# A change to a kernel

A Trainium2 kernel in Tile for eight cores. Each change is traced through the code before it is run; then its result is given, and at the end why.

## The inputs

From the reference program:

~~~python
kernel_name = 'mk_xattn_seq_d2_seqx_r8_a01c1d'
~~~

The reference program's inputs, by name, type and shape, before any split over the cores:

~~~text
x: bfloat16 [2, 512, 128]
ctx_768: bfloat16 [2, 154, 96]
L0_xattn_Wq: bfloat16 [128, 128]
L0_xattn_bq: bfloat16 [128]
L0_xattn_Wk: bfloat16 [96, 128]
L0_xattn_bk: bfloat16 [128]
L0_xattn_Wv: bfloat16 [96, 128]
L0_xattn_bv: bfloat16 [128]
L0_xattn_Wo: bfloat16 [128, 128]
L0_xattn_bo: bfloat16 [128]
L0_xattn_ln_g: bfloat16 [128]
L0_xattn_ln_b: bfloat16 [128]
L0_xattn_W1: bfloat16 [128, 512]
L0_xattn_b1: bfloat16 [512]
L0_xattn_W2: bfloat16 [512, 128]
L0_xattn_b2: bfloat16 [128]
L1_xattn_Wq1: bfloat16 [128, 1024]
L1_xattn_Wk1: bfloat16 [128, 1024]
L1_xattn_Wv1: bfloat16 [128, 1024]
L1_xattn_Wo1: bfloat16 [1024, 128]
L1_xattn_bo1: bfloat16 [128]
L1_xattn_Wq2: bfloat16 [128, 1024]
L1_xattn_Wk2: bfloat16 [96, 1024]
L1_xattn_Wv2: bfloat16 [96, 1024]
L1_xattn_Wo2: bfloat16 [1024, 128]
L1_xattn_bo2: bfloat16 [128]
L1_xattn_Wp: bfloat16 [128, 1024]
L1_xattn_bp: bfloat16 [1024]
L1_xattn_Wf: bfloat16 [512, 128]
L1_xattn_bf: bfloat16 [128]
L1_xattn_g1: bfloat16 [128]
L1_xattn_b1: bfloat16 [128]
L1_xattn_g2: bfloat16 [128]
L1_xattn_b2: bfloat16 [128]
L1_xattn_g3: bfloat16 [128]
L1_xattn_b3: bfloat16 [128]
~~~

## The kernel

This version passes the check below. Parts that the changes do not touch are left out, as marked.

~~~python
import numpy as np
import ml_dtypes
from concourse import mybir
import concourse.bass as bass
AF = mybir.ActivationFunctionType
OP = mybir.AluOpType
BF = mybir.dt.bfloat16
F32 = mybir.dt.float32
P = 128
SAFE_LO, SAFE_HI = 1e-30, 1e30
EXPSET = "natural_log_exp_and_others"
GELUSET = "gelu_and_others"
def input_shard_spec():
    return {
        "x": ("core_a", ("core_b", "hbm"), None),
        "ctx_768": ("core_a", None, None),
        "L1_xattn_Wq1": (None, ("core_a", "core_b", "hbm")),
        "L1_xattn_Wk1": (None, ("core_a", "core_b", "hbm")),
        "L1_xattn_Wq2": (None, ("core_b", "hbm")),
        "L1_xattn_Wk2": (None, ("core_b", "hbm")),
        "L1_xattn_Wv2": (None, ("core_b", "hbm")),
    }
def _consts():
    p = np.arange(P)
    bd = (p[:, None] // 32 == p[None, :] // 32).astype(np.float32)
    h = np.arange(16)
    live = (p[:, None] % 32 < 26)
    m0 = ((p[:, None] // 32 == h[None, :] // 4) & live).astype(np.float32)
    m2 = ((p[:, None] // 32 == h[None, :] % 4) & live).astype(np.float32)
    mj = ((p[:, None] // 8) % 4 == np.arange(4)[None, :]).astype(np.float32)
    hm = (p[:, None] // 8 == h[None, :]).astype(np.float32)
    return np.concatenate([bd, m0, m2, mj, hm], axis=1).astype(ml_dtypes.bfloat16)
def _ind4():
    ind4 = np.zeros((4, 4, P))
    for c in range(4):
        ind4[c, c] = 1
    return ind4.reshape(4, 512).astype(ml_dtypes.bfloat16)
def kernel(tc, ins, outs):
# ... lines 39 to 49 left out
    with (
# ... lines 51 to 55 left out
        tc.psum_pool(name="pm", bufs=2) as pm,
        tc.psum_pool(name="po", bufs=2) as po,
        tc.psum_pool(name="pss", bufs=2) as pss,
    ):
        def after(inst, first):
            tc.add_manual_dep(inst.ins, first.ins.name,
                              mybir.DependencyInfo(mybir.DependencyClass.NoSync, mybir.DependencyReason.DATA),
                              reason="order")
        def wt(name, shape, src, eng):
            t = wp.tile(shape, BF, name=name)
            last[0] = eng.dma_start(out=t[:], in_=src)
            if eng is nc.gpsimd:
                after(last[0], idi)
            return t
        last = [None]
        def row(src, n=1):
            return src[:].rearrange("(a f) -> a f", a=n)
        zero = wp.tile([P, 8], BF, name="zero")
        seen = wp.tile([P, 2, 8], BF, name="seen")
        nc.vector.memset(zero[:], 0.0)
        zf = wp.tile([P, P], BF, name="zf")
        nc.vector.memset(zf[:], 0.0)
        def fill(t, n, prev):
            for _ in range(n):
                if t.dtype == BF:
                    m = nc.tensor.transpose(t, zf[:], zf[:])
                else:
                    m = nc.tensor.matmul(t, lhsT=zf[:], rhs=zf[:], start=True, stop=True)
                if prev is not None:
                    after(m, prev)
            return m
        seent = pm.tile([P, P], F32, tag="m", name="seenp")
        seenp = seent[0:1, 0:1]
        sni = nc.tensor.matmul(seenp, lhsT=zero[:, 0:1], rhs=zero[:, bass.ds(slot0, 1)], start=True, stop=True)
        ident_t = wp.tile([P, P], BF, name="ident")
        nc.vector.memset(ident_t[:], 0.0)
        vlist = [("bq", L0), ("bv", L0), ("ln_g", L0), ("ln_b", L0),
                 ("g1", L1), ("b1", L1), ("g2", L1), ("b2", L1), ("g3", L1), ("b3", L1)]
        vc = wp.tile([P, len(vlist)], BF, name="vc")
        bqd = nc.gpsimd.dma_start(out=vc[:, 0:1], in_=L0("bq")[:].rearrange("(p a) -> p a", a=1))
        idi = nc.gpsimd.affine_select(out=ident_t[:], in_=ident_t[:], compare_op=OP.not_equal, fill=1.0, base=0,
                                      pattern=[[-1, P]], channel_multiplier=1)
        ident = ident_t[:]
        after(idi, bqd)
        mj16 = wp.tile([P, 4, 4], F32, name="mj16")
        nc.vector.memset(mj16[:], 1.0)
        for base, sign in ((0, -1), (7, 1)):
            sel = nc.gpsimd.affine_select(out=mj16[:], in_=mj16[:], compare_op=OP.is_ge, fill=0.0, base=base,
                                          pattern=[[8 * sign, 4], [32 * sign, 4]], channel_multiplier=-sign)
            after(sel, idi)
            idi = sel
        col = {(n, f is L0): i for i, (n, f) in enumerate(vlist)}
        rows = wp.tile([1, 5, P], BF, name="rows")
        rlist = [("bo", L0), ("b2", L0), ("bo1", L1), ("bo2", L1), ("bf", L1)]
        roff = {n: i for i, (n, f) in enumerate(rlist)}
        def vload(n, f, eng):
            i = col[(n, f is L0)]
            last[0] = eng.dma_start(out=vc[:, i:i + 1], in_=f(n)[:].rearrange("(p a) -> p a", a=1))
            if eng is nc.gpsimd:
                after(last[0], idi)
        def rload(n, f, eng):
            last[0] = eng.dma_start(out=rows[:, roff[n], :], in_=row(f(n)))
        sp, act, gp = nc.sync, nc.scalar, nc.gpsimd
        cx = wt("cx", [77, 2, 96], ins["ctx_768"][0].rearrange("(p two) f -> p two f", two=2), sp)
        x0 = wt("x0", [P, P], ins["x"][0], act)
        wk0 = wt("wk0", [96, P], L0("Wk")[:, :], sp)
        wq0 = wt("wq0", [P, P], L0("Wq")[:, :], act)
        cst = wt("cst", [P, 180], ctab[:, :], sp)
        tables = {"last": nc.scalar.preload_act_table_set(EXPSET)}
        after(tables["last"], last[0])
        wv0 = wt("wv0", [96, P], L0("Wv")[:, :], sp)
        wk2 = wt("wk2", [96, 256], L1("Wk2")[:, :], sp)
        wv2 = wt("wv2", [96, 256], L1("Wv2")[:, :], sp)
        vload("ln_b", L0, gp)
        b1r = wt("b1r", [4, P], row(L0("b1"), 4), gp)
        ind4 = wt("ind4", [4, 512], itab[:, :], gp)
        wo0 = wt("wo0", [P, P], L0("Wo")[:, :], gp)
        vload("bv", L0, gp)
        rload("bo", L0, gp)
        after(last[0], idi)
        vload("ln_g", L0, gp)
        gpl = last[0]
        vload("g1", L1, sp)
        wq2 = wt("wq2", [P, 256], L1("Wq2")[:, :], sp)
        wq1 = wt("wq1", [P, P], L1("Wq1")[:, :], sp)
        wk1 = wt("wk1", [P, P], L1("Wk1")[:, :], sp)
        w1 = wt("w1", [P, 512], L0("W1")[:, :], sp)
        rload("b2", L0, sp)
        w2 = wt("w2", [P, 4, P], L0("W2").rearrange("(c p) f -> p c f", p=P), sp)
        vload("b1", L1, sp)
        wv1 = wt("wv1", [P, 1024], L1("Wv1")[:, :], sp)
        wo1 = wt("wo1", [P, 8, P], L1("Wo1").rearrange("(c p) f -> p c f", p=P), sp)
        rload("bo1", L1, sp)
        vload("g2", L1, sp)
        vload("b2", L1, sp)
        wo2 = wt("wo2", [P, 8, P], L1("Wo2").rearrange("(c p) f -> p c f", p=P), sp)
        rload("bo2", L1, sp)
        vload("g3", L1, sp)
        vload("b3", L1, sp)
        wpp = wt("wpp", [P, 1024], L1("Wp")[:, :], sp)
        bpr = wt("bpr", [4, 2, P], L1("bp").rearrange("(a c f) -> c a f", a=2, c=4), sp)
        wf = wt("wf", [P, 4, P], L1("Wf").rearrange("(c p) f -> p c f", p=P), sp)
        rload("bf", L1, sp)
        bd = cst[:, 0:P]
        m0 = cst[:, 128:144]
        m2 = cst[:, 144:160]
        mj = cst[:, 160:164]
        hm = cst[:, 164:180]
        ones = wp.tile([1, P], BF, name="ones")
        onesc = wp.tile([P, 1], BF, name="onesc")
        nc.vector.memset(onesc[:], 1.0)
        nc.vector.memset(ones[:], 1.0)
        eps = wp.tile([P, 1], F32, name="eps")
        nc.vector.memset(eps[:], 1e-5)
        mhalf = wp.tile([P, 1], F32, name="mhalf")
        nc.vector.memset(mhalf[:], -0.5)
        v0m = ap.tile([P, 16, 9], BF, name="v0m")
        v0l = ap.tile([P, 16, 9], BF, name="v0l")
        vo = ap.tile([P, 16, 65], BF, name="vo")
        ctxT = ap.tile([96, 160], BF, name="ctxT")
        KM, KL, VM, VL, XW = 0, 512, 640, 900, 965
        xco = ap.tile([P, XW], BF, name="xco")
        vmo = xco[:, VM:VL].rearrange("p (h d) -> p h d", d=65)
        vlo = xco[:, VL:XW]
        nc.vector.memset(ctxT[:, 154:160], 0.0)
        nc.vector.memset(v0m[:, :, 8:9], 1.0)
        nc.vector.memset(vmo[:, :, 64:65], 1.0)
        nc.vector.memset(vlo[:, 64:65], 1.0)
        nc.vector.memset(vo[:, :, 64:65], 1.0)
        def misc(shape, dt=F32, nm="m"):
            return pm.tile(shape, dt, tag="m", name=nm)
        def rowbias(ps, n, start, stop):
            nc.tensor.matmul(ps, lhsT=ones[:, 0:ps.shape[0]], rhs=rows[:, roff[n], :], start=start, stop=stop)
        def c_(n, l0=False):
            i = col[(n, l0)]
            return vc[:, i:i + 1]
        nc.vector.tensor_copy(seen[:, 0, 0:1], zero[:, bass.ds(slotv, 1)])
        after(nc.gpsimd.tensor_copy(seen[:, 1, 0:1], zero[:, bass.ds(slotp, 1)]), gpl)
        fill(seent[:], 9, sni)
        tcx = misc([96, 2, 80], BF, nm="tcx")
        for i in range(2):
            tci = nc.tensor.transpose(tcx[:, i, 0:77], cx[:, i, :], ident[0:77, 0:77])
        nc.vector.tensor_copy(ctxT[:, 0:154].rearrange("p (a b) -> p a b", a=2), tcx[:, :, 0:77])
        tx = misc([P, P], BF, nm="tx")
        fill(tx[:], 1, tci)
        txi = nc.tensor.transpose(tx[:], x0[:], ident)
        xT = ap.tile([P, P], BF, name="xT")
        xti = nc.vector.tensor_copy(xT[:], tx[:])
        ctxl4 = ap.tile([96, 4, 32], BF, name="ctxl4")
        ctxL = ctxl4[:].rearrange("p a b -> p (a b)")
        kpm = [pss.tile([P, P], F32, tag="s", name="kpm") for _ in range(2)]
        kpl = po.tile([P, P], F32, tag="o", name="kpl")
        qps = po.tile([P, P], F32, tag="o", name="qps")
        fill(kpm[0][:], 1, txi)
        for t in kpm:
            kpi = nc.tensor.matmul(t[:], lhsT=wk0[:], rhs=ctxT[:, 0:128], start=True, stop=True)
        qpi = nc.tensor.matmul(qps[:], lhsT=wq0[:], rhs=xT[:], start=True, stop=True)
        after(qpi, kpi)
        kli = nc.tensor.matmul(kpl[:], lhsT=wk0[:], rhs=ctxT[:, 128:160].unsqueeze(1).broadcast_to([96, 4, 32]),
                               start=True, stop=True)
        after(kli, qpi)
        qpi = kli
        mjf = ap.tile([P, 4], F32, name="mjf")
        after(nc.vector.tensor_reduce(mjf[:], mj16[:], axis=mybir.AxisListType.X, op=OP.add), xti)
        kb = [ap.tile([P, 3, P], BF, name="kb0"), ap.tile([P, 1, P], BF, name="kb1")]
        kbi = nc.vector.tensor_tensor(kb[0][:], kpm[0][:].unsqueeze(1).broadcast_to([P, 3, P]),
                                      mjf[:, 0:3].unsqueeze(2).broadcast_to([P, 3, P]), op=OP.mult)
        nc.scalar.activation(kb[1][:, 0, :], kpm[1][:], AF.Copy, scale=mjf[:, 3:4])
        q0 = ap.tile([P, P], BF, name="q0")
        nc.scalar.activation(q0[:], qps[:], AF.Identity, bias=c_("bq", True))
        k0l = ap.tile([P, P], BF, name="k0l")
        k0l4 = ap.tile([P, 4, P], BF, name="k0l4")
        kli = nc.vector.tensor_tensor(k0l[:], kpl[:], bd, op=OP.mult)
        after(kli, kbi)
        kli = nc.vector.tensor_tensor(k0l4[:], k0l[:].unsqueeze(1).broadcast_to([P, 4, P]),
                                      mj.unsqueeze(2).broadcast_to([P, 4, P]), op=OP.mult)
        sc0 = float(8 ** -0.5)
        el = ap.tile([P, 512], BF, name="el")
        e0 = ap.tile([P, 4, 512], BF, name="e0")
        vps = misc([P, 2, P], nm="vps")
        fi = fill(vps[:, 0, :], 6, qpi)
        def scores0(gq, prev):
            s = pss.tile([P, 2, 4, P], F32, tag="s", name="s")
            for j in range(4):
                for u in range(2):
                    g = gq * 2 + u
                    lhsT = kb[0][32 * g:32 * g + 32, j, :] if j < 3 else kb[1][32 * g:32 * g + 32, 0, :]
                    s0i = nc.tensor.matmul(s[:, u, j, :], lhsT=lhsT, rhs=q0[32 * g:32 * g + 32, :],
                                           start=True, stop=True, tile_position=(32 * g, 0))
                    after(s0i, prev)
            tables["last"] = nc.scalar.activation(e0[:, 2 * gq:2 * gq + 2, :].rearrange("p u f -> p (u f)"),
                                                  s[:].rearrange("p u b f -> p (u b f)"), AF.Exp, scale=sc0)
            return s0i
        s0i = scores0(0, fi)
        sl = po.tile([P, 4, P], F32, tag="o", name="sl")
        s0i = fill(sl[:, 0, :], 3, s0i)
        for j in range(4):
            sli = nc.tensor.matmul(sl[:, j, :], lhsT=k0l4[:, j, :], rhs=q0[:], start=True, stop=True)
            after(sli, s0i)
        nc.scalar.activation(el[:], sl[:].rearrange("p a b -> p (a b)"), AF.Exp, scale=sc0)
        s0i = scores0(1, sli)
        for t, v in ((ctxl4[:], ctxT[:, 128:160].unsqueeze(1).broadcast_to([96, 4, 32])), (v0l[:, :, 8:9], m0.unsqueeze(2))):
            after(nc.vector.tensor_copy(t, v), kli)
        after(nc.tensor.matmul(vps[:, 0, :], lhsT=ctxT[:, 0:128], rhs=wv0[:], start=True, stop=True), sli)
        nc.tensor.matmul(vps[:, 1, :], lhsT=ctxL, rhs=wv0[:], start=True, stop=True)
        nc.vector.tensor_copy(v0m[:, :, 0:8], vps[:, 0, :].rearrange("p (h d) -> p h d", h=16))
        nc.vector.tensor_tensor(v0l[:, :, 0:8], vps[:, 1, :].rearrange("p (h d) -> p h d", h=16),
                                m0.unsqueeze(2).broadcast_to([P, 16, 8]), op=OP.mult)
        k2 = ap.tile([P, 2, 160], BF, name="k2")
        t = misc([P, 2, 160], nm="k2ps")
        for i in range(2):
            k2i = nc.tensor.matmul(t[:, i, :], lhsT=wk2[:, i * P:(i + 1) * P], rhs=ctxT[:], start=True, stop=True)
            after(k2i, s0i)
        nc.vector.tensor_copy(k2[:], t[:])
        t = misc([P, 2, 4, 64], nm="v2ps")
        v2p = [nc.tensor.matmul(t[:, 0], lhsT=ctxT[:, 0:128], rhs=wv2[:], start=True, stop=True),
               nc.tensor.matmul(t[:, 1], lhsT=ctxL, rhs=wv2[:], start=True, stop=True)]
        acts = [nc.scalar.copy(vmo[:, :, 0:64], t[:, 0])]
        for j in range(4):
            js = slice(32 * j, 32 * j + 32)
            acts.append(nc.scalar.copy(vlo[js, 0:64], t[js, 1, j, :]))
        wT = ap.tile([P, 4, P], BF, name="wT")
        def wturn(a, ws, pe=None, dve=None):
            t = misc([P, 2, P], BF, nm="wTp")
            for i, w in enumerate(ws):
                tr = nc.tensor.transpose(t[:, i, :], w, ident)
                if pe is not None:
                    after(tr, pe)
            ev = (nc.vector.tensor_copy if dve is not None else nc.scalar.copy)(wT[:, a:a + 2, :], t[:])
            if dve is None:
                acts.append(ev)
            if dve is not None:
                after(ev, dve)
            return tr
        wk1g = wp.tile([P, P], BF, name="wk1g")
        wki = nc.gpsimd.tensor_scalar(wk1g[:], wk1[:], scalar1=c_("g1"), scalar2=None, op0=OP.mult)
        after(wki, gpl)
        w1g = wp.tile([P, 512], BF, name="w1g")
        nc.gpsimd.tensor_scalar(w1g[:], w1[:], scalar1=c_("ln_g", True), scalar2=None, op0=OP.mult)
        wt2 = wturn(2, (wq2[:, 0:P], wq2[:, P:2 * P]))
        for a in acts:
            after(a, tables["last"])
            tables["last"] = a
        identf = wp.tile([P, P], F32, name="identf")
        after(nc.vector.tensor_copy(identf[:], ident), kli)
        o0 = po.tile([P, 16, 9], F32, tag="o", name="o0")
        fill(o0[:].rearrange("p a b -> p (a b)")[:, 0:P], 7, k2i)
        terms = [(e0, h, h) for h in range(8)] + [(el, j, slice(j, 16, 4)) for j in range(4)] + [(e0, h, h) for h in range(8, 16)]
        o0i = None
        for n, (t, k, h) in enumerate(terms):
            prev = o0i
            lhsT = el[:, k * P:(k + 1) * P] if t is el else e0[:, k // 4, (k % 4) * P:(k % 4 + 1) * P]
            o0i = nc.tensor.matmul(o0[:, h, :], lhsT=lhsT, rhs=(v0l if t is el else v0m)[:, h, :],
                                   start=(n == 0), stop=(n == len(terms) - 1), skip_group_check=True)
            if prev is not None:
                after(o0i, prev)
            if n == 11:
                after(v2p[0], o0i)
                after(v2p[1], v2p[0])
                after(wt2, v2p[1])
                o0i = wt2
        rall = ap.tile([P, 48, 1], F32, name="rall")
        r0 = rall[:, 0:16]
        nc.vector.reciprocal(r0, o0[:, :, 8:9])
        a0 = ap.tile([P, P], BF, name="a0")
        nc.vector.tensor_tensor(a0[:].rearrange("p (h d) -> p h d", h=16), o0[:, :, 0:8],
                                r0.broadcast_to([P, 16, 8]), op=OP.mult)
        hpst = [pss.tile([P, 8, P], F32, tag="s", name="hps") for _ in range(2)]
        hbi = o0i
        for hps, ks in zip(hpst, ((0, 1), (1, 4))):
            hb = [nc.tensor.matmul(hps[:, 0:ks[1] - ks[0], :], lhsT=b1r[:], rhs=ind4[:, P * ks[0]:P * ks[1]], start=True, stop=False,
                                   skip_group_check=True)]
            for k in range(*ks):
                hb.append(nc.tensor.matmul(hps[:, k - ks[0], :], lhsT=w1[:, k * P:(k + 1) * P], rhs=c_("ln_b", True).broadcast_to([P, P]),
                                           start=False, stop=False, skip_group_check=True))
            for m in hb[:2] if ks[0] == 0 else hb[:1]:
                after(m, hbi)
                hbi = m
        ta = misc([P, P], BF, nm="ta")
        tai = nc.tensor.transpose(ta[:], a0[:], ident)
        after(tai, hbi)
        aT = ap.tile([P, P], BF, name="aT")
        ati = nc.vector.tensor_scalar(aT[:], ta[:], scalar1=c_("bv", True), scalar2=None, op0=OP.add)
        ops = po.tile([P, P], F32, tag="o", name="ops")
        rbi = nc.tensor.matmul(ops[:], lhsT=ones[:], rhs=rows[:, roff["bo"], :], start=True, stop=False)
        after(rbi, tai)
        opi = nc.tensor.matmul(ops[:], lhsT=aT[:], rhs=wo0[:], start=False, stop=True)
        wturn(0, (wq1[:], wk1g[:]), tai, ati)
        dve_last, zti = [None], [None]
        hti, mvi, hni, tpi = [None], [None], [None], [None]
        def layernorm_T(src, gname, bname, l0, tag, then_gelu, keep=None, mid=None, tp=None, z=None, hold=None, root=None):
            st = dp.tile([P, 6], F32, name="st", tag="st")
            mv = dp.tile([P, 2], F32, name="mv", tag="mv")
            nc.vector.bn_stats(st[:], src)
            mvi[0] = nc.vector.bn_aggr(mv[:], st[:])
            lv = dp.tile([P, 1], F32, name="lv", tag="lv")
            rs = dp.tile([P, 1], F32, name="rs", tag="rs")
            if root is not None:
                dve_last[0] = nc.vector.tensor_scalar(lv[:], mv[:, 1:2], scalar1=1e-5, scalar2=None, op0=OP.add)
                root.tensor_tensor(rs[:], lv[:], mhalf[:], op=OP.pow)
            else:
                ln = nc.scalar.activation(lv[:], mv[:, 1:2], AF.Ln, bias=eps[:])
                ex = nc.scalar.activation(rs[:], lv[:], AF.Exp, scale=-0.5)
            if tables and root is None:
                after(ln, tables["last"])
                tables["last"] = ex
                if then_gelu:
                    tables["last"] = nc.scalar.preload_act_table_set(GELUSET)
                    after(tables["last"], ex)
            if keep is not None:
                kpi_ = nc.vector.tensor_copy(keep, src)
                after(kpi_, mvi[0] if root is None else dve_last[0])
                src = keep
                dve_last[0] = kpi_
            if mid is not None:
                mid()
            hn = dp.tile([P, P], BF, name="hn", tag="hn")
            if hold is not None:
                hold = dve_last[0]
            hni[0] = nc.vector.tensor_scalar(hn[:], src, scalar1=mv[:, 0:1], scalar2=rs[:], op0=OP.subtract, op1=OP.mult)
            if hold is not None:
                after(hni[0], hold)
            if tp is None:
                tp = misc([P, P], BF, nm="tp")
            tpi[0] = nc.tensor.transpose(tp[:], hn[:], ident)
            if z is not None:
                zti[0] = nc.vector.tensor_copy(z, tp[:])
                if gname is None:
                    hti[0] = zti[0]
                    return None
            hT = ap.tile([P, P], BF, name="hT" + tag)
            hti[0] = nc.vector.tensor_scalar(hT[:], tp[:], scalar1=c_(gname, l0), scalar2=c_(bname, l0),
                                             op0=OP.mult, op1=OP.add)
            return hT
        fps = po.tile([P, P], F32, tag="o", name="fps")
        xo = ap.tile([P, P], F32, name="xo")
        fpi = [None]
        def residual0():
            after(nc.vector.tensor_tensor(xo[:], ops[:], x0[:], op=OP.add), mvi[0])
            after(nc.tensor.matmul(fps[:], lhsT=ones[:], rhs=rows[:, roff["b2"], :], start=True, stop=False), mps_last[0])
            fpi[0] = nc.tensor.matmul(fps[:], lhsT=identf[:], rhs=xo[:], start=False, stop=False)
        mps, mps_last = [], [None]
        for u in range(2):
            t = misc([P, P], nm="mps")
            mpi = nc.tensor.matmul(t[:], lhsT=wT[64 * u:64 * u + 64, 0, :], rhs=wT[64 * u:64 * u + 64, 1, :],
                                   start=True, stop=True, tile_position=(64 * u, 0))
# ... lines 402 to 404 left out
        for m in hb[1:]:
            after(m, mpi)
            mpi = m
        fill(hpst[0][:, 4, :], 6, mpi)
        zT0 = ap.tile([P, P], BF, name="zT0")
        layernorm_T(ops[:], None, None, True, "0", True, None, residual0, None, zT0[:])
        mo = ap.tile([P, 2 * P], BF, name="mo")
        for u in range(2):
            after(nc.vector.tensor_copy(mo[:, u * P:(u + 1) * P], mps[u][:]), mvi[0])
        mall = ap.tile([P, 8, 2 * P], BF, name="mall")
# ... lines 415 to 418 left out
        tp1 = misc([P, P], BF, nm="tp")
        fill(tp1[:], 4, tpi[0])
        hg = ap.tile([P, 4, P], BF, name="hg")
        for k in range(4):
            hmm = nc.tensor.matmul(hpst[k > 0][:, k - (k > 0), :], lhsT=w1g[:, k * P:(k + 1) * P], rhs=zT0[:], start=False,
                                   stop=(k in (0, 3)), skip_group_check=True)
        for a, b in ((0, 1), (1, 3), (3, 4)):
            gl = nc.scalar.activation(hg[:, a:b, :], hpst[a > 0][:, a - (a > 0):b - (a > 0), :], AF.Gelu)
            after(gl, tables["last"])
            tables["last"] = gl
        tables["last"] = nc.scalar.preload_act_table_set(EXPSET)
        after(tables["last"], gl)
        fill(tp1[:], 5, hmm)
        for c in range(4):
            f4 = nc.tensor.matmul(fps[:], lhsT=hg[:, c, :], rhs=w2[:, c, :], start=False, stop=(c == 3))
        x1 = ap.tile([P, P], F32, name="x1")
        fill(tp1[:], 18, f4)
        zT = ap.tile([P, P], BF, name="zT")
        xnT = layernorm_T(fps[:], "g1", "b1", False, "1", False, x1[:], None, tp1, zT[:], root=nc.gpsimd)
        gT = ap.tile([P, 16, P], BF, name="gT")
        gmm = [None]
        def dchain(inst):
            if dve_last[0] is not None:
                after(inst, dve_last[0])
            dve_last[0] = inst
        def gproj(g):
            t = pm.tile([P, 4, P], F32, tag="m", name="gps") if g % 2 == 0 else po.tile([P, 4, P], F32, tag="o", name="gps")
            if g == 0:
                fill(t[:, 0, :], 5, tpi[0])
            for i in range(4):
                h = 4 * g + i
                gmm[0] = nc.tensor.matmul(t[:, i, :], lhsT=mall[:, h // 2, (h % 2) * P:(h % 2 + 1) * P], rhs=xnT[:],
                                          start=True, stop=True)
                after(gmm[0], smm[0])
            dchain(nc.vector.tensor_copy(gT[:, 4 * g:4 * g + 4, :], t[:]))
        def vproj(b):
            t = pm.tile([P, 8, 64], F32, tag="m", name="vp") if b == 0 else po.tile([P, 8, 64], F32, tag="o", name="vp")
            vpi = nc.tensor.matmul(t[:], lhsT=xnT[:], rhs=wv1[:, 512 * b:512 * b + 512], start=True, stop=True)
            after(vpi, gmm[0])
            smm[0] = vpi
            if b == 0:
                nc.scalar.copy(vo[:, 0:8, 0:64], t[:])
            else:
                dchain(nc.vector.tensor_copy(vo[:, 8:16, 0:64], t[:]))
        smm = [tpi[0]]
# ... lines 464 to 468 left out
        wpg = wp.tile([P, 1024], BF, name="wpg")
        dchain(nc.vector.tensor_scalar(wpg[:], wpp[:], scalar1=c_("g3"), scalar2=None, op0=OP.mult))
        xall = ap.tile([P, 8, P], BF, name="xall")
        va = [ap.tile([P, 8, 260], BF, name="va%d" % g) for g in range(4)]
        xka = ap.tile([P, 8, VM], BF, name="xka")
        xva = ap.tile([P, 8, XW - VM], BF, name="xva")
        own = [vo[:, 4 * g:4 * g + 4, :].rearrange("p a d -> p (a d)") for g in range(4)]
        xg = ap.tile([P, 8, P], BF, name="xg")
        cg = ap.tile([96, 8, 160], BF, name="cg")
        moves = [(xall, zT[:])] + list(zip(va, own)) + [(xka, xco[:, 0:VM]), (xva, xco[:, VM:XW]), (xg, x0[:]), (cg, ctxT[:])]
        vx = [ap.tile([P, 4, 260], BF, name="vx%d" % g) for g in range(4)]
        def take(g):
            dchain(nc.vector.tensor_copy(vx[g][:], va[g][:, bass.ds(slotv, 4), :]))
        cct = tc.collective(replica_groups=groups, shared_outs=[m[0][:] for m in moves], sems=len(moves) - 1)
        cc = cct.__enter__()
        def send(k):
            cc.remote_dma_broadcast_einops(moves[k][0][:], moves[k][1], remote_sem=cc.sems[min(k, 7)], repeat="R p f -> S p R f")
        def recv_(k):
            cc.wait_inc(cc.sems[k], 16, acquire=[moves[k][0][:]])
# ... lines 488 to 492 left out
        def xslot(c):
            return xall[:, bass.ds(slot0 + c, 1), :].rearrange("p a f -> p (a f)")
        on = ap.tile([P, 16, 64], BF, name="on")
        oT = ap.tile([P, 8, P], BF, name="oT")
        def vslot(c, g, i):
            return vx[g][:, c, 65 * i:65 * i + 65]
        pe_last = [None]
        def chain(inst):
            if pe_last[0] is not None:
                after(inst, pe_last[0])
            pe_last[0] = inst
        def achain(inst):
            after(inst, tables["last"])
            tables["last"] = inst
        def norm(ops_, g, base, on, late=None):
            r = rall[:, base + 4 * g:base + 4 * g + 4]
            dchain(nc.vector.reciprocal(r, ops_[:, :, 64:65]))
            if late is not None:
                late.append((ops_, r, g))
                return
            dchain(nc.vector.tensor_tensor(on[:, 4 * g:4 * g + 4, :], ops_[:, :, 0:64], r.broadcast_to([P, 4, 64]), op=OP.mult))
        def turn(g, on, oT, tag="m", n=0):
            t = {"m": pm, "s": pss, "o": po}[tag].tile([P, 2, P], BF, tag=tag, name="oTp") if isinstance(tag, str) else tag
            if n:
                pe_last[0] = fill(t[:, 0, :], n, pe_last[0])
            for i in range(2):
                chain(nc.tensor.transpose(t[:, i, :], on[:, 4 * g + 2 * i:4 * g + 2 * i + 2, :].rearrange("p a d -> p (a d)"), ident))
            return oT[:, 2 * g:2 * g + 2, :], t[:]
        def evac(d, s, eng):
            if eng == "d":
                dchain(nc.vector.tensor_copy(d, s))
            else:
                achain(nc.scalar.copy(d, s))
        def proj(g, oT, wo, y):
            for i in range(2):
                k = 2 * g + i
                chain(nc.tensor.matmul(y, lhsT=oT[:, k, :], rhs=wo[:, k, :], start=False, stop=(k == 7)))
# ... lines 530 to 532 left out
        def scores(k):
            n = len(groups_[k])
            s = pss.tile([P, 2, 512], F32, tag="s", name="s")
            if k == 0:
                fill(s[:, 0, 0:P], 2, smm[0])
            for u, (g, c) in enumerate(groups_[k]):
                smm[0] = nc.tensor.matmul(s[:, u, :], lhsT=xslot(c), rhs=gT[:, 4 * g:4 * g + 4, :].rearrange("p a b -> p (a b)"),
                                          start=True, stop=True)
                if pe_last[0] is not None:
                    chain(smm[0])
            e = ep.tile([P, 2, 512], BF, tag="e", name="e")
            tables["last"] = nc.scalar.activation(e[:, 0:n, :], s[:, 0:n, :], AF.Exp, scale=0.125)
            for u, cell in enumerate(groups_[k]):
                es[cell] = e[:, u, :]
        scores(0)
# ... lines 548 to 555 left out
        for u in range(2):
            t = pm.tile([P, 2, 160], F32, tag="m", name="kk") if u else po.tile([P, 2, 160], F32, tag="o", name="kk")
# ... lines 558 to 562 left out
            for lo, hi, n in ((KM, KL, P), (KL, VM, 32)):
                off = 0 if n == P else P
                dst = xco[:, lo:hi].rearrange("p (i u s) -> p u i s", i=2, u=2)[:, u]
                dchain(nc.vector.tensor_copy(dst, t[:, :, off:off + n]))
        send(5)
        recv_(3)
# ... lines 569 to 575 left out
        v2m = ap.tile([P, 4, 260], BF, name="v2m")
        kxm = [ap.tile([P, 512], BF, name="kxm%d" % c) for c in range(4)]
        kxl = ap.tile([P, 4, P], BF, name="kxl")
        v2l = [ap.tile([P, 2, 260], BF, name="v2l%d" % c) for c in range(2)]
        def kcopy(c, base, eng):
            return eng.tensor_copy(kxm[c][:], xka[:, bass.ds(base + c, 1), KM:KL].rearrange("p a f -> p (a f)"))
        for c in (2, 3):
            kcopy(c, slotp, nc.gpsimd)
        for c in range(2):
            v2i = nc.gpsimd.tensor_tensor(v2l[c][:].rearrange("p c (j d) -> p c j d", d=65),
                                          xva[:, bass.ds(slotp + 2 * c, 2), VL - VM:XW - VM].unsqueeze(2).broadcast_to([P, 2, 4, 65]),
                                          m2[:, 0:4].unsqueeze(1).unsqueeze(3).broadcast_to([P, 2, 4, 65]), op=OP.mult)
        okall = ap.tile([P, 8], F32, name="okall")
        after(nc.gpsimd.memset(okall[:], 0.0), v2i)
        y1 = None
        ogs = {}
        def norm_late():
            for o_, r_, g in late:
                dchain(nc.vector.tensor_tensor(on[:, 4 * g:4 * g + 4, :], o_[:, :, 0:64], r_.broadcast_to([P, 4, 64]), op=OP.mult))
        late = []
        def attend(*qs, **kw):
            for q in qs:
                g, c = cells[q]
                if c == 0:
                    ogs[g] = (pss if g == 3 else po).tile([P, 4, 65], F32, tag="s" if g == 3 else "o", name="og")
                og = ogs[g]
                for i in range(4):
                    chain(nc.tensor.matmul(og[:, i, :], lhsT=es[cells[q]][:, i * P:(i + 1) * P], rhs=vslot(c, g, i),
                                           start=(c == 0 and i == 0), stop=(c == 3 and i == 3), skip_group_check=True))
                if c == 3:
                    norm(og, g, 16, on, late if kw else None)
        scores(4)
        attend(0, 1, 2)
# ... lines 609 to 639 left out
        x2 = ap.tile([P, P], F32, name="x2")
        y2 = misc([P, P], nm="y2")
        sl2 = po.tile([P, 4, P], F32, tag="o", name="sl2")
        fill(sl2[:, 0, :], 10, pe_last[0])
        def residual2():
            chain(nc.tensor.matmul(y2[:], lhsT=ones[:], rhs=rows[:, roff["bo2"], :], start=True, stop=False))
            chain(nc.tensor.matmul(y2[:], lhsT=identf[:], rhs=x2[:], start=False, stop=False))
            fill(sl2[:, 0, :], 5, pe_last[0])
            dchain(nc.vector.tensor_copy(kxl[:], xka[:, bass.ds(slotv, 4), KL:VM]))
            dchain(kcopy(0, slotv, nc.vector))
# ... lines 650 to 655 left out
        on2 = ap.tile([P, 16, 64], BF, name="on2")
        oT2 = ap.tile([P, 8, P], BF, name="oT2")
        el2 = ap.tile([P, 3, P], BF, name="el2")
        e2 = []
        fill(sl2[:, 0, :], 5, tpi[0])
        for g in range(3):
            nc.tensor.matmul(sl2[:, g, :], lhsT=kxl[:, g, :], rhs=x2T[:], start=True, stop=True)
        tables["last"] = nc.scalar.activation(el2[:], sl2[:, 0:3, :], AF.Exp, scale=0.125)
        s = pss.tile([P, 8, P], F32, tag="s", name="s2")
        pe_last[0] = nc.tensor.matmul(s[:, 3, :], lhsT=kxl[:, 3, :], rhs=x2T[:], start=True, stop=True)
        for i in range(4):
            chain(nc.tensor.matmul(s[:, 4 + i, :], lhsT=kxm[0][:, i * P:i * P + P], rhs=x2T[:], start=True, stop=True))
        e = ep.tile([P, 5, P], BF, tag="e", name="e2")
        tables["last"] = nc.scalar.activation(e[:], s[:, 3:8, :], AF.Exp, scale=0.125)
        e2.append(e[:, 1:5, :])
        els = [el2[:, 0, :], el2[:, 1, :], el2[:, 2, :], e[:, 0, :]]
        def cross_scores(g):
            s = (pss, pss, po, pm)[g].tile([P, 4, P], F32, tag="ssom"[g], name="s2")
            for i in range(4):
                mm = nc.tensor.matmul(s[:, i, :], lhsT=kxm[g][:, i * P:i * P + P], rhs=x2T[:], start=True, stop=True)
                chain(mm)
            e = ep.tile([P, 4, P], BF, tag="e", name="e2")
            tables["last"] = nc.scalar.activation(e[:], s[:], AF.Exp, scale=0.125)
            e2.append(e[:])
        late.clear()
        def cross_unit(g, t=None):
            og = (pss, po)[g % 2].tile([P, 4, 65], F32, tag="so"[g % 2], name="og2")
            chain(nc.tensor.matmul(og[:], lhsT=els[g], rhs=v2l[g // 2][:, g % 2, :].rearrange("p (h d) -> p h d", d=65),
                                   start=True, stop=False, skip_group_check=True))
            if t is not None:
                pe_last[0] = fill(t, 2, pe_last[0])
            for i in range(4):
                chain(nc.tensor.matmul(og[:, i, :], lhsT=e2[g][:, i, :], rhs=v2m[:, g, 65 * i:65 * i + 65],
                                       start=False, stop=(i == 3), skip_group_check=True))
            norm(og, g, 32, on2, late if g > 1 else None)
        cross_scores(1)
        cross_scores(2)
# ... lines 693 to 697 left out
        def gbias(t, base, lo, hi):
            hst.append((t, base, lo, hi))
            chain(nc.tensor.matmul(t, lhsT=bpr[:, base // 4, :], rhs=ind4[:, P * lo:P * hi], start=True, stop=False))
            for c in range(lo, hi):
                k = base + c
                chain(nc.tensor.matmul(t[:, c - lo, :], lhsT=wpp[:, k * P:(k + 1) * P], rhs=c_("b3").broadcast_to([P, P]),
                                       start=False, stop=False))
        hgt = [pss.tile([P, 8, P], F32, tag="s", name="hgt")]
        cross_unit(3, hgt[0][:, 4, :])
        for o_, r_, g in late:
            dchain(nc.vector.tensor_tensor(on2[:, 4 * g:4 * g + 4, :], o_[:, :, 0:64], r_.broadcast_to([P, 4, 64]), op=OP.mult))
        evac(*turn(0, on2, oT2), "a")
        evac(*turn(1, on2, oT2, "o"), "a")
        gbias(hgt[0][:, 0:1, :], 4, 0, 1)
        pe_last[0] = fill(hgt[0][:, 4, :], 2, pe_last[0])
        evac(*turn(2, on2, oT2), "a")
        proj(0, oT2, wo2, y2[:])
        evac(*turn(3, on2, oT2, "s"), "d")
        proj(1, oT2, wo2, y2[:])
        pe_last[0] = fill(hgt[0][:, 4, :], 2, pe_last[0])
        proj(2, oT2, wo2, y2[:])
        proj(3, oT2, wo2, y2[:])
        x3 = ap.tile([P, P], F32, name="x3")
        hgt.append(pss.tile([P, 8, P], F32, tag="s", name="hgt"))
        hat = [po.tile([P, 4, P], F32, tag="o", name="hat") for _ in range(2)]
# ... lines 723 to 725 left out
        zT3 = ap.tile([P, P], BF, name="zT3")
        layernorm_T(y2[:], None, None, False, "3", True, x3[:], None, None, zT3[:])
        ok = ap.tile([P, 48], F32, name="ok")
        ok2 = ap.tile([P, 48], F32, name="ok2")
        okp = ap.tile([P, 1], F32, name="okp")
        rf = rall[:].rearrange("p a b -> p (a b)")
        nc.gpsimd.tensor_scalar(ok[:], rf, scalar1=SAFE_LO, scalar2=None, op0=OP.is_ge)
        nc.gpsimd.tensor_scalar(ok2[:], rf, scalar1=SAFE_HI, scalar2=None, op0=OP.is_le)
        nc.gpsimd.tensor_tensor(ok2[:], ok2[:], ok[:], op=OP.mult)
        okr = nc.vector.tensor_reduce(okp[:], ok2[:], axis=mybir.AxisListType.X, op=OP.min)
        after(okr, mvi[0])
        with tc.collective(replica_groups=groups, shared_outs=[okall[:]], sems=1) as cc:
            (recv,) = cc.sems
            cc.remote_dma_broadcast_einops(okall[:].unsqueeze(2), okp[:], remote_sem=recv, repeat="R p f -> S p R f")
            cc.wait_inc(recv, 16, acquire=[okall[:]])
        gg = ap.tile([P, 4, P], BF, name="gg")
        ag = ap.tile([P, 4, P], BF, name="ag")
        okb = ap.tile([P, 8], BF, name="okb")
# ... lines 744 to 748 left out
        x3h = ap.tile([P, 2, P], BF, name="x3h")
# ... lines 750 to 765 left out
        oki = ap.tile([1, 8], mybir.dt.int32, name="oki")
        okm = ap.tile([1, 1], mybir.dt.int32, name="okm")
# ... lines 768 to 770 left out
        for a, b, gt in ((0, 1, hst[0][0]), (1, 3, hst[1][0]), (3, 4, hst[3][0])):
            gl = nc.scalar.activation(gg[:, a:b, :], gt, AF.Gelu)
            after(gl, tables["last"])
            tables["last"] = gl
            agi = nc.vector.tensor_tensor(ag[:, a:b, :], hat[0][:, a:b, :], gg[:, a:b, :], op=OP.mult)
            for e in range(2):
                for c in range(a, b):
# ... lines 778 to 780 left out
        xf = ap.tile([64, 2 * P], BF, name="xf")
        nc.scalar.copy(xf[:, 0:P], y3[0][:])
        nc.scalar.copy(xf[:, P:2 * P], y3[1][:])
        every = ap.tile([64, 8, 2 * P], BF, name="every")
# ... lines 785 to 793 left out
        def fallback():
            ds = bass.ds
            X = mybir.AxisListType.X
            def ft(shape, name, dt=BF):
                return fp.tile(shape, dt, tag=name, name=name)
            def transposed(src, name, rows_=P, cols=P):
                t = misc([cols, rows_], BF, nm="ftp")
                nc.tensor.transpose(t[:], src, ident)
                o = ft([cols, rows_], name)
                nc.vector.tensor_copy(o[:], t[:])
                return o
            def mm_sb(lhsT, rhs, m, n, name):
                t = misc([m, n], nm="fmm")
                nc.tensor.matmul(t[:], lhsT=lhsT, rhs=rhs, start=True, stop=True)
                o = ft([m, n], name)
                nc.vector.tensor_copy(o[:], t[:])
                return o
            def attend(qT, kT, scale, dst, vals, d):
# ... lines 812 to 818 left out
                nc.vector.tensor_reduce(mx[:], s[:], axis=X, op=OP.max)
                nc.vector.tensor_scalar(nm[:], mx[:], scalar1=-scale, scalar2=None, op0=OP.mult)
                p = ft([P, n], "fp%d" % n)
                nc.scalar.activation(p[:], s[:], AF.Exp, bias=nm[:], scale=scale, accum_out=sm[:])
                nc.vector.reciprocal(rc[:], sm[:])
                parts = [transposed(p[:, a:min(a + P, n)], "fpT%d" % (a + n), cols=min(P, n - a)) for a in range(0, n, P)]
                o = po.tile([P, d], F32, tag="o", name="fo")
                for i, (pt, v) in enumerate(zip(parts, vals)):
                    nc.tensor.matmul(o[:], lhsT=pt[:], rhs=v, start=(i == 0), stop=(i == len(vals) - 1))
                nc.vector.tensor_scalar(dst, o[:], scalar1=rc[:], scalar2=None, op0=OP.mult)
            def out_proj(onat, w, bias, res, name):
                y = po.tile([P, P], F32, tag="o", name="fy")
                rowbias(y[:], bias, True, False)
                for k in range(8):
                    oT_ = transposed(onat[:, k * P:(k + 1) * P], "foT")
                    nc.tensor.matmul(y[:], lhsT=oT_[:], rhs=w[:, k, :], start=False, stop=(k == 7))
                o = ft([P, P], name, F32)
                nc.vector.tensor_tensor(o[:], y[:], res, op=OP.add)
                return o
            tables.clear()
            x1g = ap.tile([P, 8, P], F32, name="x1g")
            xng = ap.tile([P, 8, P], BF, name="xng")
            zng = ap.tile([P, 8, P], BF, name="zng")
            fout = ap.tile([P, 8, P], BF, name="fout")
            with tc.For_i(0, 8, 1) as i:
# ... lines 844 to 851 left out
                nc.vector.tensor_scalar(qT[:], t[:], scalar1=c_("bq", True), scalar2=None, op0=OP.add)
                kT = mm_sb(wk0[:], cT[:, 0:154], P, 154, "fkT")
                vM = mm_sb(cT[:, 0:128], wv0[:], P, P, "fvM")
                vL = mm_sb(cT[:, 128:154], wv0[:], 26, P, "fvL")
                an = ft([P, P], "fan")
                with tc.For_i(0, 16, 1) as h:
                    qm = ft([P, P], "fqm")
                    nc.vector.tensor_tensor(qm[:], qT[:], hm[:, ds(h, 1)].broadcast_to([P, P]), op=OP.mult)
                    oh = ft([P, 8], "foh")
                    vh = ft([P, 8], "fvh")
# ... lines 862 to 870 left out
                ops_ = po.tile([P, P], F32, tag="o", name="fops")
# ... lines 872 to 876 left out
                hp = pss.tile([P, 4, P], F32, tag="s", name="fhp")
# ... lines 878 to 882 left out
                f_ = po.tile([P, P], F32, tag="o", name="ff")
# ... lines 884 to 894 left out
            with tc.For_i(0, 8, 4) as b0:
# ... lines 896 to 899 left out
                with tc.For_i(0, 4, 1) as j:
# ... lines 901 to 936 left out
                    for base in (4, 0):
                        t = pss.tile([P, 4, P], F32, tag="s", name="fhp")
# ... lines 939 to 945 left out
                    ag_ = ft([P, 4, P], "fag")
                    nc.vector.tensor_tensor(ag_[:], hh[1][:], gg_[:], op=OP.mult)
                    y = po.tile([P, P], F32, tag="o", name="fy3")
                    rowbias(y[:], "bf", True, False)
# ... lines 950 to 958 left out
~~~

## The check

Each version is built for the chip and then run in the instruction-level simulator with its race detector on. The run must end, and the outputs must be finite and agree with the reference within bounds. A version can fail by a data race, a semaphore race, a deadlock, NaN or inf, wrong values, a read of memory that it has not written, or a refusal by the build. The simulator fills memory that was never written with NaN and refuses most reads of bytes that still belong to an earlier tile. Tile gives a tile its slot at its first write; tiles of one tag take their slots in the order in which the code first writes them, while other ready work may be reordered; a deadlock over slots is found when the kernel is built.

## Change 1, to the kernel above

~~~diff
--- before.py
+++ after.py
@@ -203,26 +203,30 @@
         xti = nc.vector.tensor_copy(xT[:], tx[:])
         ctxl4 = ap.tile([96, 4, 32], BF, name="ctxl4")
         ctxL = ctxl4[:].rearrange("p a b -> p (a b)")
-        kpm = [pss.tile([P, P], F32, tag="s", name="kpm") for _ in range(2)]
+        qps = pss.tile([P, P], F32, tag="s", name="qps")
         kpl = po.tile([P, P], F32, tag="o", name="kpl")
-        qps = po.tile([P, P], F32, tag="o", name="qps")
+        kpm = [po.tile([P, P], F32, tag="o", name="kpm"), pss.tile([P, P], F32, tag="s", name="kpm")]
         fill(kpm[0][:], 1, txi)
-        for t in kpm:
-            kpi = nc.tensor.matmul(t[:], lhsT=wk0[:], rhs=ctxT[:, 0:128], start=True, stop=True)
+        kpi = nc.tensor.matmul(kpm[0][:], lhsT=wk0[:], rhs=ctxT[:, 0:128], start=True, stop=True)
         qpi = nc.tensor.matmul(qps[:], lhsT=wq0[:], rhs=xT[:], start=True, stop=True)
         after(qpi, kpi)
+        kpi = nc.tensor.matmul(kpm[1][:], lhsT=wk0[:], rhs=ctxT[:, 0:128], start=True, stop=True)
+        after(kpi, qpi)
+        qpi = kpi
         kli = nc.tensor.matmul(kpl[:], lhsT=wk0[:], rhs=ctxT[:, 128:160].unsqueeze(1).broadcast_to([96, 4, 32]),
                                start=True, stop=True)
         after(kli, qpi)
         qpi = kli
         mjf = ap.tile([P, 4], F32, name="mjf")
         after(nc.vector.tensor_reduce(mjf[:], mj16[:], axis=mybir.AxisListType.X, op=OP.add), xti)
-        kb = [ap.tile([P, 3, P], BF, name="kb0"), ap.tile([P, 1, P], BF, name="kb1")]
-        kbi = nc.vector.tensor_tensor(kb[0][:], kpm[0][:].unsqueeze(1).broadcast_to([P, 3, P]),
-                                      mjf[:, 0:3].unsqueeze(2).broadcast_to([P, 3, P]), op=OP.mult)
-        nc.scalar.activation(kb[1][:, 0, :], kpm[1][:], AF.Copy, scale=mjf[:, 3:4])
         q0 = ap.tile([P, P], BF, name="q0")
         nc.scalar.activation(q0[:], qps[:], AF.Identity, bias=c_("bq", True))
+        kb = [ap.tile([P, n, P], BF, name="kb%d" % i) for i, n in enumerate((2, 1, 1))]
+        kbi = nc.vector.tensor_tensor(kb[0][:], kpm[0][:].unsqueeze(1).broadcast_to([P, 2, P]),
+                                      mjf[:, 0:2].unsqueeze(2).broadcast_to([P, 2, P]), op=OP.mult)
+        prev, kbi = kbi, nc.vector.tensor_scalar(kb[1][:, 0, :], kpm[0][:], scalar1=mjf[:, 2:3], scalar2=None, op0=OP.mult)
+        after(kbi, prev)
+        nc.scalar.activation(kb[2][:, 0, :], kpm[1][:], AF.Copy, scale=mjf[:, 3:4])
         k0l = ap.tile([P, P], BF, name="k0l")
         k0l4 = ap.tile([P, 4, P], BF, name="k0l4")
         kli = nc.vector.tensor_tensor(k0l[:], kpl[:], bd, op=OP.mult)
@@ -233,27 +237,31 @@
         el = ap.tile([P, 512], BF, name="el")
         e0 = ap.tile([P, 4, 512], BF, name="e0")
         vps = misc([P, 2, P], nm="vps")
-        fi = fill(vps[:, 0, :], 6, qpi)
-        def scores0(gq, prev):
+        fi = fill(vps[:, 0, :], 3, qpi)
+        def scores0(gq, js, prev):
             s = pss.tile([P, 2, 4, P], F32, tag="s", name="s")
-            for j in range(4):
+            for i, j in enumerate(js):
                 for u in range(2):
                     g = gq * 2 + u
-                    lhsT = kb[0][32 * g:32 * g + 32, j, :] if j < 3 else kb[1][32 * g:32 * g + 32, 0, :]
-                    s0i = nc.tensor.matmul(s[:, u, j, :], lhsT=lhsT, rhs=q0[32 * g:32 * g + 32, :],
+                    lhsT = kb[max(j - 1, 0)][32 * g:32 * g + 32, j if j < 2 else 0, :]
+                    s0i = nc.tensor.matmul(s[:, u, i, :], lhsT=lhsT, rhs=q0[32 * g:32 * g + 32, :],
                                            start=True, stop=True, tile_position=(32 * g, 0))
                     after(s0i, prev)
-            tables["last"] = nc.scalar.activation(e0[:, 2 * gq:2 * gq + 2, :].rearrange("p u f -> p (u f)"),
-                                                  s[:].rearrange("p u b f -> p (u b f)"), AF.Exp, scale=sc0)
+            n = len(js)
+            exp0(e0[:, 2 * gq:2 * gq + 2, P * js[0]:P * (js[0] + n)], s[:, :, 0:n, :].rearrange("p u b f -> p u (b f)"))
             return s0i
-        s0i = scores0(0, fi)
+        def exp0(dst, src):
+            ei = nc.scalar.activation(dst, src, AF.Exp, scale=sc0)
+            after(ei, tables["last"])
+            tables["last"] = ei
+        s0i = scores0(0, (2, 3), scores0(0, (0, 1), fi))
         sl = po.tile([P, 4, P], F32, tag="o", name="sl")
-        s0i = fill(sl[:, 0, :], 3, s0i)
+        s0i = fill(sl[:, 0, :], 5, s0i)
         for j in range(4):
             sli = nc.tensor.matmul(sl[:, j, :], lhsT=k0l4[:, j, :], rhs=q0[:], start=True, stop=True)
             after(sli, s0i)
-        nc.scalar.activation(el[:], sl[:].rearrange("p a b -> p (a b)"), AF.Exp, scale=sc0)
-        s0i = scores0(1, sli)
+        exp0(el[:], sl[:].rearrange("p a b -> p (a b)"))
+        s0i = scores0(1, range(4), sli)
         for t, v in ((ctxl4[:], ctxT[:, 128:160].unsqueeze(1).broadcast_to([96, 4, 32])), (v0l[:, :, 8:9], m0.unsqueeze(2))):
             after(nc.vector.tensor_copy(t, v), kli)
         after(nc.tensor.matmul(vps[:, 0, :], lhsT=ctxT[:, 0:128], rhs=wv0[:], start=True, stop=True), sli)
~~~

### Trace

1. The diff, hunk by hunk.
 - Tiles: `qps` moves to pool `pss` (tag "s"), `kpm[0]` to `po` (tag "o"), and `kpm[1]` stays in `pss`.
 - Matmuls: the order becomes kpm[0], qps, kpm[1], kpl.
 - `kb` becomes three tiles of 2, 1 and 1 blocks; `kb[1]` is written by a new VectorE `tensor_scalar`; `q0` is issued earlier.
 - `fill(vps...)` goes from 6 to 3 and `fill(sl...)` from 3 to 5.
 - `scores0` takes `js`; the first half uses two "s" tiles of two blocks each, so three "s" tiles replace two.
 - `exp0` chains every exponential through `tables["last"]`, including `el`.

2. PSUM slots of tag "s". Is a slot taken while a needed reader is still blocked? The largest tile is `[P, 8, P]` F32, 4 KiB, two banks, so bufs=2 gives four banks; "m" and "o" take two each, eight in all, unchanged. First writes run qps (slot 0), kpm[1] (slot 1), s(0,1) (slot 0), s(2,3) (slot 1), s(1, all) (slot 0), hps (slot 1), hps (slot 0). Slot 0 frees when `q0` has read `qps`; slot 1 when `kb[2]` has read `kpm[1]`; slot 0 again after the first exponential. None of these readers needs a later tile of the tag: `q0` needs only `qps` and `bq`, `kb[2]` only `kpm[1]` and `mjf`, and the first exponential only its own scores and the table preload. No cycle here.

3. Tag "o". First writes are kpm[0] (through `fill(kpm[0][:], 1, txi)`), kpl, sl, o0. `sl` waits for both readers of `kpm[0]`, the VectorE writes of `kb[0]` and `kb[1]`. These need `mjf`, which follows `xti` and the GpSimd selects. `o0` waits for the `k0l` read of `kpl`, ordered by `after(kli, kbi)` behind the new `kb[1]` write. All lie upstream of `sl`. The `tile()` calls come in another order (qps, kpl, kpm), but the first writes decide, and kpm[0] precedes kpl in both code and the chain kpi, qpi, kpi, kli.

4. Python names. `prev, kbi = kbi, nc.vector.tensor_scalar(...)` evaluates the right side first, so `prev` is the `kb[0]` write and `kbi` the new one; `after(kbi, prev)` points forward in program order. `scores0` has its own parameter `prev`, and the later `prev = o0i` loop assigns before reading. `exp0` is defined after `scores0` but before its first call. In `scores0(0, (2, 3), scores0(0, (0, 1), fi))` the inner call runs completely first, so the (0,1) tile is written first. `js[0]` on `range(4)` is 0.

5. Which key block does each trip use? With `kb[max(j - 1, 0)]` and index `j if j < 2 else 0`: j=0 gives kb[0] block 0; j=1 gives kb[0] block 1; j=2 gives kb[1] block 0, scaled by `mjf[:, 2:3]`; j=3 gives kb[2] block 0, scaled by `mjf[:, 3:4]`. The `kb[0]` write uses `mjf[:, 0:2]`. Each block keeps its old mask column, and both `kpm` tiles hold the same product of `wk0` and `ctxT[:, 0:128]`.

6. Placement of scores. Trip gq=0, js=(2,3): i=0 writes `s[:, u, 0, :]` for j=2, i=1 writes `s[:, u, 1, :]` for j=3. The destination is `e0[:, 0:2, 256:512]`, the source `s[:, :, 0:2, :]` as `[P, 2, 256]`; shapes agree. For (0,1) the destination is columns 0:256. Last trip, gq=1 with range(4): destination `e0[:, 2:4, 0:512]`, source all four blocks. So e0 is fully written, and column 128*j of group g still holds block j. The blocks 2:4 of the half-used tiles are neither written nor read, so no unwritten byte reaches the exponential.

7. Can row tiles collide in a bank? The Trainium skill's PSUM page says TensorE writes from different row tiles must not meet in one bank. Here u=0 is at `s[:, 0, ...]`, bytes 0 to 2047, and u=1 at bytes 2048 to 4095: one bank per row tile, with groups 0 and 1 (then 2 and 3) on distinct u. Shrinking to two blocks keeps the u stride of 512 words. When slot 0 passes from groups 0/1 to 2/3, the exponential read lies between, and Tile releases the slot only after it.

8. Engine pairs on banks. `kpm[0]` is read only by VectorE, `kpm[1]` and `qps` only by ScalarE, and each tile owns whole banks. Both VectorE reads of `kpm[0]` sit on one engine. Same-tile accesses across engines are ordered by the dependency tracker.

9. Operand legality. `tensor_scalar(kb[1][:, 0, :], kpm[0][:], scalar1=mjf[:, 2:3], ...)` has one PSUM tensor input, an fp32 [P,1] scalar in SBUF and a bf16 SBUF output; pointer scalars do not count toward the one-PSUM-input limit. `mjf` is written earlier on VectorE, a read after write that Tile synchronises. The exponential reads two runs of 256 across two banks; the old read also spanned both. The fills of `kpm[0]`, `vps` and `sl` target fp32 tiles, hence take the `matmul` branch with `start=True`, and the real matmuls overwrite with `start=True` too.

10. Do the new edges on ScalarE close a loop? The chain is preload, exp(0,1), exp(2,3), el, exp(group half 1), then `acts`. exp(2,3) needs `kb[2]`, a ScalarE copy that depends on no exponential. `el` needs `sl`, whose matmuls follow the (2,3) scores on TensorE; s(1) follows `sli`, and its slot needs exp(0,1), already first in the chain. `acts[0]` needs `v2p`, placed after term 11 of `o0`, which reads e0 of heads 0 to 7 and `el`, all earlier in the chain. Every edge points forward, so the loop does not form.

11. Downstream tiles. The odd number of "s" tiles swaps which slot each `hps` takes; the first waits for exp(2,3), the second for the last exponential, both of them ahead of work that `o0` already needs. `k2i` still follows the last `s0i`. Fill counts change only filler work on tiles that are overwritten.

12. Forecast: no fault followed from any step. The riskiest new access is the third "s" tile reusing slot 0 while two-block score tiles circulate; it is closed by `exp0(...)` reading the first tile with no dependence on the third. A pass is expected.

Verdict before the run: it passes the check (chance of passing: 92 in 100).

### Result

The version passed the check.

## Why change 1 passed

A near version deadlocked:

~~~text
concourse.bass_interp.DeadlockException: Deadlock detected!
Tile kb_255 (needed by I-258, InstTensorScalarPtr from kernel.py::227) is waiting for a slot of tag 'kb' (without tag= or offset=, a tile's tag is its name) of pool 'a' (bufs=1); all of that tag's slots are held by kb_254.
If the tiles on a line above must be live at the same time, raise bufs= for their tag or give some of them another tag.
Core 0, ins I-259, InstActivation from kernel.py::229 deadlocked waiting for instruction I-258, InstTensorScalarPtr from kernel.py::227 to start in instruction I-259
[cut]
~~~

From that version to this one:

~~~diff
--- before.py
+++ after.py
@@ -222,5 +222,5 @@
         q0 = ap.tile([P, P], BF, name="q0")
         nc.scalar.activation(q0[:], qps[:], AF.Identity, bias=c_("bq", True))
-        kb = [ap.tile([P, n, P], BF, name="kb") for n in (2, 1, 1)]
+        kb = [ap.tile([P, n, P], BF, name="kb%d" % i) for i, n in enumerate((2, 1, 1))]
         kbi = nc.vector.tensor_tensor(kb[0][:], kpm[0][:].unsqueeze(1).broadcast_to([P, 2, P]),
                                       mjf[:, 0:2].unsqueeze(2).broadcast_to([P, 2, P]), op=OP.mult)
~~~

The place most likely to break is the split of the scaled keys into three tiles, because all three are live together. `scores0` reads `kb[0]`, `kb[1]` and `kb[2]` for groups 0 and 1, and again in `scores0(1, range(4), sli)`, whose matmuls `after` orders behind `sli` and so behind the (2,3) scores, so none can be released before the others are written.

The line that keeps this right is `kb = [ap.tile([P, n, P], BF, name="kb%d" % i) for i, n in enumerate((2, 1, 1))]`. It gives the names kb0, kb1 and kb2, hence three tags with one slot each.

The near version used `name="kb"` for all three. Its message states the rule: without `tag=` or `offset=` a tile's tag is its name, and pool 'a' has bufs=1. `kb_254` held the single slot; `kb_255`, needed by I-258, an InstTensorScalarPtr from line 227 (counted from the hunk header, the new `tensor_scalar` that writes `kb[1]`), waited for it. The holder could not be freed, since the score matmuls of `scores0(1, range(4), sli)` read it, and `after` orders them behind `sli` and so behind the (2,3) scores, which read the other two. I-259, an InstActivation from line 229, which by the same count is the `kb[2]` copy, then waited for I-258.

The PSUM moves close as well: each new "s" or "o" tile waits only for readers that need no later tile of its tag.

On a chip. No chip run of this version is shown, and a pass in the simulator leaves that open.

The trace in hindsight. The forecast was right, but the trace missed the deciding point: step 1 records "`kb` becomes three tiles of 2, 1 and 1 blocks" and step 5 checks their indices, while no step checks their names, tags or slots in `ap`. Only the PSUM tags "s" and "o" were traced for slots. The claim in step 12 that the third "s" tile is the riskiest access is therefore misplaced: the `kb` slots are where the near version hung.

Recounted and sound: four "s" banks, `kb[max(j - 1, 0)]` for j from 0 to 3, 512-word u stride, e0 columns 0:256 and 256:512. The result settles the doubts on slot cycles and the ScalarE chain. Step 10 used the printed `acts` lines; no step rested on left-out code.

To carry over. When a change splits a buffer into several tiles that are live at once, check each tile's tag, which is its name when no `tag=` or `offset=` is given, against the `bufs` of that tag, in SBUF pools as well as in PSUM.
